# A change to a kernel

A Trainium2 kernel in raw Bass. Each change is traced through the code before it is run; then its result is given, and at the end why.

## The inputs

From the reference program:

~~~python
kernel_name = 'mk_lm_tower_d2_tok_ids512_r4_5a3b27'
~~~

The reference program's inputs, by name, type and shape:

~~~text
x: int32 [1, 2048]
L0_tok_conv_w: float32 [128, 8000, 3]
L0_attn_g: float32 [128]
L0_attn_W1: float32 [128, 128]
L0_attn_b1: float32 [128]
L0_attn_W2: float32 [128, 128]
L0_attn_b2: float32 [128]
L0_attn_dw_w: float32 [128, 128, 9]
L0_attn_dw_b: float32 [128]
L0_attn_pw_w: float32 [128, 128, 1]
L0_attn_pw_b: float32 [128]
L0_attn_Wi: float32 [128, 128]
L0_attn_bi: float32 [128]
L0_attn_Wr: float32 [128, 128]
L0_attn_br: float32 [128]
L0_attn_lam: float32 [128]
L0_attn_Wm1: float32 [128, 512]
L0_attn_bm1: float32 [512]
L0_attn_Wm2: float32 [512, 128]
L0_attn_bm2: float32 [128]
L0_ffn_Wg: float32 [128, 8]
L0_ffn_W1: float32 [8, 128, 128]
L0_ffn_b1: float32 [8, 128]
L0_ffn_W2: float32 [8, 128, 128]
L0_ffn_b2: float32 [8, 128]
L0_ffn_gamma: float32 [8, 128]
L0_ffn_beta: float32 [8, 128]
L1_attn_A: float32 [64, 64]
L1_attn_Bm: float32 [64, 128]
L1_attn_Cm: float32 [128, 64]
L1_attn_Dm: float32 [128, 128]
L1_attn_Wi: float32 [128, 128]
L1_attn_bi: float32 [128]
L1_attn_Wo: float32 [128, 128]
L1_attn_bo: float32 [128]
L1_attn_gamma: float32 [128]
L1_attn_beta: float32 [128]
L1_ffn_gate_w: float32 [16, 128]
L1_ffn_re_w1: float32 [16, 128, 512]
L1_ffn_re_b1: float32 [16, 512]
L1_ffn_re_w2: float32 [16, 512, 128]
L1_ffn_re_b2: float32 [16, 128]
L1_ffn_se_w1: float32 [2, 128, 512]
L1_ffn_se_b1: float32 [2, 512]
L1_ffn_se_w2: float32 [2, 512, 128]
L1_ffn_se_b2: float32 [2, 128]
~~~

## The kernel

This version passes the check below. Parts that the changes do not touch are left out, as marked.

~~~python
from contextlib import ExitStack
import concourse.bass as bass
from concourse import mybir
F32 = mybir.dt.float32
I32 = mybir.dt.int32
BF16 = mybir.dt.bfloat16
U32 = mybir.dt.uint32
ALU = mybir.AluOpType
ACT = mybir.ActivationFunctionType
AX = mybir.AxisListType
P = 128
T = 2048
NT = T // P
GT = 4
NG = NT // GT
GC = GT * P
# ... lines 17 to 20 left out
E0 = 8
E1 = 16
TOP1 = 4
SHARED = 2
ES = E1 + SHARED
FC = 4
# ... lines 27 to 34 left out
ROW_BM2, ROW_BI, ROW_BO, ROW_B2, ROW_GAMMA = 0, 1, 2, 3, 3 + E0
ROWS = 3 + 2 * E0
FH = FC * P
XRING = 8
# ... lines 39 to 46 stand in the diff
        self.at = {key: n for n, key in enumerate(keys)}
        assert len(self.at) == len(keys)
        self.filled = ctx.enter_context(nc.semaphore(f"{name}_filled"))
        self.emptied = ctx.enter_context(nc.semaphore(f"{name}_emptied"))
        self.issued = 0
    def fill(self, pe, key):
        n = self.at[key]
        assert n == self.issued, (key, n, self.issued)
        self.issued += 1
        if n >= 2:
            pe.wait_ge(self.emptied, n - 1)
        return self.banks[n % 2]
    def full(self, eng, key):
        n = self.at[key]
        eng.wait_ge(self.filled, n + 1)
        return self.banks[n % 2]
    def taken(self, eng, key):
# ... lines 64 to 70 stand in the diff
        def sem(name):
            return ctx.enter_context(nc.semaphore(name))
# ... lines 73 to 91 left out
        w_b2 = sb("w_b2", [ES, P])
        w_sh1 = w_e1[:].rearrange("p e d -> p (e d)").rearrange("p (e f) -> p e f", e=SHARED)
        w_sh2 = w_e2[:].rearrange("p e d -> p (e d)").rearrange("p (e f) -> p e f", e=SHARED)
# ... lines 95 to 102 stand in the diff
        def spread_row(at, n=1):
            return row[:, at * P:(at + n) * P]
        tok = sb("tok", [P, NT + 2], I32)
        work = sb("work", [P, 8192])
# ... lines 107 to 114 stand in the diff
        gl, lx, rg, ig = (early[:, n, :] for n in range(4))
        late = sb("late", [P, 2, T])
        ra, rb = (late[:, n, :] for n in range(2))
        zc = sb("zc", [P, 2, GC])
        sq = sb("sq", [P, 2, GC])
# ... lines 120 to 131 left out
        comb = sb("comb", [P, NT, ES])
# ... lines 133 to 135 left out
        ss = sb("ss", [P, NT, E0])
        sc = sb("sc", [P, NT, E0])
# ... lines 138 to 142 left out
        woC = sb("woC", [NS, P])
        woD = sb("woD", [P, P])
# ... lines 145 to 151 stand in the diff
        cnt = sb("cnt", [P, 6, E1])
        cnt_i = sb("cnt_i", [P, E1], I32)
        slot_f = sb("slot_f", [P, TOP1, NT])
        slot = sb("slot", [P, TOP1, NT], I32)
# ... lines 156 to 161 stand in the diff
        hpre = zc
        hT = sq[:].rearrange("p n (f c) -> p n f c", c=P)
        pst = ctx.enter_context(nc.psum_tensor("pst", [P, 8, GC], F32))
        bank = [pst[:, b, :] for b in range(8)]
        G, I = range(NG), range(NT)
# ... lines 167 to 177 stand in the diff
        mv_keys += [("l1", g) for g in G] + [(w, c) for c in G for w in ("z", "lx")]
        mv_keys += [("wm1", g, m) for g in G for m in range(MULT)]
        mv_keys += [("state", i) for i in I] + [("carry", k) for k in range(SCAN_LEVELS)]
        mq = BankQueue(nc, ctx, "for_dve", bank[4:6], mv_keys)
# ... lines 182 to 189 stand in the diff
        ld_ssm = sem("ld_ssm")
        ld_attn = sem("ld_attn")
        ld_moe = sem("ld_moe")
        ld_rows = sem("ld_rows")
# ... lines 194 to 212 stand in the diff
        dve_step = sem("dve_step")
# ... lines 214 to 216 left out
        x_ready = sem("x_ready")
# ... lines 218 to 231 left out
        y0_ready = sem("y0_ready")
        sq0_ready = sem("sq0_ready")
        ss0_ready = sem("ss0_ready")
        sd0_ready = sem("sd0_ready")
        v0_ready = sem("v0_ready")
        moe_ready = sem("moe_ready")
        hb_ready = sem("hb_ready")
# ... lines 239 to 241 left out
        comb1_ready = sem("comb1_ready")
# ... lines 243 to 245 left out
        V_A, V_C, V_D, V_U, V_E = (NG * n for n in range(5))
# ... lines 247 to 258 stand in the diff
                    step(u, k)
            for u in range(XRING * full, RT):
                step(u, 0)
        block = ctx.enter_context(nc.Block())
        @block.sync
        def _(sp):
            sp.dma_start(tok[:], ids).then_inc(ld_ids, 16)
            for dst, src in ((w_a, ssm_a), (w_c, ssm_c), (w_d, ssm_d), (w_oT, ssm_woT), (w_bT, ssm_bT),
                             (w_iT, ssm_wiT)):
                sp.dma_start(dst[:], src).then_inc(ld_ssm, 16)
# ... lines 269 to 275 stand in the diff
            sp.dma_start(w_m2[:], wm2).then_inc(ld_attn, 16)
            sp.dma_start(row[:], rows.partition_broadcast(P)).then_inc(ld_rows, 16)
# ... lines 278 to 309 stand in the diff
                    sp.wait_ge(ry_filled, RT)
                sp.dma_start(sum_in[a], sums_dram[a][0:T, :].rearrange("(p i) d -> p (i d)", i=NT)
                             ).then_inc(ld_sum[a], 16)
            sp.wait_ge(total_ready, 1)
            sp.dma_start(out[0].rearrange("(p i) d -> p i d", i=NT), h[:]).then_inc(out_done, 16)
            sp.wait_ge(out_done, 16)
        @block.gpsimd
        def _(pool):
            steps = [0]
            def link(ins):
                steps[0] += 1
                ins.then_inc(pool_step, 1)
                pool.wait_ge(pool_step, steps[0])
# ... lines 323 to 325 left out
            for j in range(NT + 2):
                n = P - 1 if j == NT + 1 else P
                g = max(0, min((j - 2) // GT, NG - 1))
                pool.indirect_dma_start(
                    out=gathered[0:n, j, :], out_offset=None, in_=table,
                    in_offset=bass.IndirectOffsetOnAxis(ap=tok[0:n, j:j + 1], axis=0)).then_inc(emb[g], 16)
            pool.wait_ge(ld_rows, 16)
            for g in G:
                s = slice(g * GT, (g + 1) * GT)
                pool.wait_ge(x1_ready, g + 1)
                link(nc.gpsimd.tensor_tensor(h[:, s, :], h[:, s, :], skip[:, s, :], ALU.add))
# ... lines 337 to 382 stand in the diff
                s = slice(g * GT, (g + 1) * GT)
# ... lines 384 to 386 left out
                nc.scalar.activation(std[:, s], mv[:, s, 1], ACT.Sqrt, bias=eps_ln).then_inc(std_ready, 1)
# ... lines 388 to 432 left out
            for g in G:
                for m in range(MULT):
# ... lines 435 to 438 left out
                    nc.scalar.activation(zc[:, n % 2, :], src, ACT.Gelu,
                                         bias=column(f"bm1_{m}")).then_inc(gelu_ready, 1)
# ... lines 441 to 449 left out
            def hidden0(g):
                if g >= 2:
                    act.wait_ge(tm.filled, tm.at[("y0", (g - 1) * GT - 1, 1)] + 1)
                for e in range(E0):
                    src = ma.full(act, ("hid0", g, e))
                    nc.scalar.activation(hid0[:, g % 2, e, :], src, ACT.Relu,
# ... lines 456 to 469 stand in the diff
            for g in G:
                if g + 1 < NG:
# ... lines 472 to 478 stand in the diff
                take_xT("xT_d", g)
# ... lines 480 to 487 left out
            act.wait_ge(exp1_dve, 1)
# ... lines 489 to 508 stand in the diff
                if n < 0 or n >= RT:
                    return
                at = k * XRING + n
                act.wait_ge(rt_filled, at + 1)
                e = act.value_load(expert_of[0:1, bass.ds(at, 1)], min_val=0, max_val=E1 - 1)
                for f in range(FC):
                    ins = nc.scalar.activation(hT[:, n % 2, f, :], bank[4 + n % 2][:, f * P:(f + 1) * P],
                                               ACT.Gelu, bias=b1T[:, bass.ds(e * FC + f, 1)])
                ins.then_inc(rt_emptied, 1)
            routed_steps(act, step)
        @block.vector
        def _(dve):
            steps = [0]
            def mark(ins):
                steps[0] += 1
                ins.then_inc(dve_step, 1)
            def settle():
                dve.wait_ge(dve_step, steps[0])
            def link(ins):
                mark(ins)
                settle()
            def stats(src, g):
                for i in range(g * GT, (g + 1) * GT):
                    ins = nc.vector.bn_stats(bn[:, i, :], src[:, i, :])
                link(ins)
                for i in range(g * GT, (g + 1) * GT):
                    ins = nc.vector.bn_aggr(mv[:, i, :], bn[:, i, :])
                ins.then_inc(var_ready, 1)
            def normalise(src, dst, first, g, scale=None, signal=True):
# ... lines 538 to 545 left out
                if signal:
                    ins.then_inc(x_ready, 1)
                else:
                    mark(ins)
# ... lines 550 to 559 stand in the diff
            link(nc.vector.memset(comb[:, :, E1:ES], 1.0 / SHARED))
            dve.wait_ge(ld_const, 64)
# ... lines 562 to 564 left out
            nc.vector.tensor_scalar(lamv[:, 0:1], lamv[:, 11:12], -1.0, None, ALU.mult).then_inc(lam_dve, 1)
# ... lines 566 to 709 left out
            dve.sem_inc(comb0_ready, 1)
            for g in G:
                s = slice(g * GT, (g + 1) * GT)
# ... lines 713 to 759 stand in the diff
                s = slice(g * GT, (g + 1) * GT)
                src = tm.full(dve, ("hm", g)).rearrange("p (i f) -> p i f", i=GT)
                nc.vector.tensor_tensor(skip[:, s, :], src,
                                        spread_row(ROW_BI).unsqueeze(1).to_broadcast([P, GT, P]),
                                        ALU.add).then_inc(tm.emptied, 1)
# ... lines 765 to 774 left out
            for k in range(SCAN_LEVELS):
                w = P - 2 ** k
                src = mq.full(dve, ("carry", k))
                nc.vector.tensor_tensor(carry[:, 1 + 2 ** k:P + 1], carry[:, 1 + 2 ** k:P + 1],
                                        src[0:NS, 0:w], ALU.add).then_inc(mq.emptied, 1)
                mq.taken(dve, ("carry", k))
            for g in G:
                s = slice(g * GT, (g + 1) * GT)
                dve.wait_ge(h2_base, g + 1)
                src = tm.full(dve, ("y_ssm", g)).rearrange("p (i f) -> p i f", i=GT)
                nc.vector.tensor_tensor(h[:, s, :], src, h[:, s, :], ALU.add).then_inc(tm.emptied, 1)
                tm.taken(dve, ("y_ssm", g))
                stats(h, g)
            for g in G:
                normalise(h, xn, V_E, g)
            for g in G:
                src = tm.full(dve, ("logit1", g))[:, 0:GT * E1].rearrange("p (i e) -> p i e", i=GT)
                nc.vector.tensor_copy(lg1[:, g * GT:(g + 1) * GT, :], src).then_inc(tm.emptied, 1)
# ... lines 793 to 817 left out
            comb1 = comb[:, :, 0:E1]
# ... lines 819 to 829 stand in the diff
            nc.vector.tensor_scalar(cnt[:, 0, :], src[:, NT * E1:NT * E1 + E1], float(P - 1), None,
                                    ALU.add).then_inc(tm.emptied, 1)
# ... lines 832 to 840 left out
            for k in range(TOP1):
# ... lines 842 to 871 stand in the diff
                if 0 <= n < RT:
                    dve.wait_ge(rh_filled, n + 1 + k * XRING)
                    nc.vector.tensor_copy(hpre[:, n % 2, :], bank[2 + n % 2]).then_inc(rh_emptied, 1)
                n = s
                if n >= 0:
                    a = n % NACC
                    e = dve.value_load(expert_of[0:1, bass.ds(n + k * XRING, 1)], min_val=0, max_val=E1 - 1)
                    dve.wait_ge(ry_filled, n + 1 + k * XRING)
                    if n >= NACC or not isinstance(k, int):
                        dve.wait_ge(summed[a], 16 * (n // NACC + k * (XRING // NACC)))
# ... lines 882 to 888 stand in the diff
                ins = nc.vector.tensor_tensor(total, total, sum_in[a], ALU.add)
# ... lines 890 to 894 left out
        def _(pe):
            def mm(out_, lhsT, rhs, start=True, stop=True):
                return nc.tensor.matmul(out_, lhsT, rhs, start=start, stop=stop)
# ... lines 898 to 974 left out
            def combine_transposed(key, n, ready):
                pe.wait_ge(ready, 1)
                for g in G:
                    dst = tr.fill(pe, (key, g))
                    for j in range(GT):
                        ins = nc.tensor.transpose(dst[0:n, j * P:(j + 1) * P], comb[:, g * GT + j, 0:n], ident[:])
                    ins.then_inc(tr.filled, 1)
            def weighted_rows(key, ckey, n, w):
                for g in G:
                    tr.taken(pe, (ckey, g))
                    dst = tm.fill(pe, (key, g))
                    for j in range(GT):
                        i = g * GT + j
                        ins = mm(dst[:, j * P:(j + 1) * P], combT[0:n, i * P:(i + 1) * P], w[:])
                    ins.then_inc(tm.filled, 1)
# ... lines 990 to 1047 left out
            for g in G:
                tr.taken(pe, ("xT_e", g))
                dst = tm.fill(pe, ("logit1", g))
                for j in range(GT):
# ... lines 1052 to 1100 stand in the diff
                n = s + 2
                if 0 <= n < RT:
                    e = expert(n, k)
                    pe.wait_ge(rx_emptied, n + 1 + k * XRING)
# ... lines 1105 to 1124 left out
def kernel(**inputs):
# ... lines 1126 to 1136 left out
    cols += [x["L1_attn_gamma"], x["L1_attn_beta"]] + list(x["L0_ffn_b1"])
    rows = [x["L0_attn_bm2"], x["L1_attn_bi"], x["L1_attn_bo"], *x["L0_ffn_b2"], *x["L0_ffn_gamma"]]
# ... lines 1139 to 1147 stand in the diff
    ids[:-1, NT + 1] = ids[1:, 1]
    arrays = {
# ... lines 1150 to 1170 left out
        "ffn_w1": c(w1.transpose(1, 0, 2)),
        "ffn_w2": c(w2.reshape(ES, FC, P, P).transpose(2, 0, 1, 3).reshape(P, ES, FH)),
# ... lines 1173 to 1185 stand in the diff
    r = run_bass_kernel_spmd(nc, [{f"in_{k}": a for k, a in arrays.items()}], core_ids=[0])
    return r.results[0]["out"]
~~~

## The check

Each version is built for the chip and then run in the instruction-level simulator with its race detector on. The run must end, and the outputs must be finite and agree with the reference within bounds. A version can fail by a data race, a semaphore race, a deadlock, NaN or inf, wrong values, a read of memory that it has not written, or a refusal by the build. The simulator fills memory that was never written with NaN and refuses most reads of bytes that still belong to an earlier tile.

## Change 1, to the kernel above

~~~diff
--- before.py
+++ after.py
@@ -39,8 +39,9 @@
 NACC = 4
 RT = -(-(T * TOP1 // P + E1 - 1) // XRING) * XRING
 LEAD = 3
-R_ID, R_COMB = P, P + 1
-RW = P + 1 + E1
+GLEAD = 5
+R_COMB = P
+RW = P + E1
 class BankQueue:
     def __init__(self, nc, ctx, name, banks, keys):
         self.banks = banks
@@ -64,7 +65,7 @@
         eng.wait_ge(self.emptied, self.at[key] + 1)
 def lm_tower_kernel(nc, ids, table, consts, cols, rows, attn_w, dw_w, wm1, wm2, moe_wg, moe_w1, moe_w2,
                     moe_beta, ssm_a, ssm_bT, ssm_c, ssm_d, ssm_wiT, ssm_woT, gate_wT, ffn_w1, ffn_w2, ffn_b1, ffn_b2,
-                    consts_bf, consts_i, tile_ids, slots_dram, sums_dram, out):
+                    consts_bf, slot_consts, rows_dram, sums_dram, out):
     with ExitStack() as ctx:
         def sb(name, shape, dt=F32):
             return ctx.enter_context(nc.sbuf_tensor(f"sb_{name}", shape, dt))
@@ -95,8 +96,9 @@
         b1T = sb("b1T", [P, ES * FC])
         tri = sb("tri", [P, P], BF16)
         ones = sb("ones", [P, P], BF16)
-        token_id = sb("token_id", [P, NT + 1], I32)
-        tile_no = sb("tile_no", [1, RT])
+        numbers = sb("numbers", [P, NT + 1 + P + RT])
+        id1, spare1 = numbers[:, 0:NT], numbers[:, NT:NT + 1]
+        pos_no, tile_no = numbers[:, NT + 1:NT + 1 + P], numbers[:, NT + 1 + P:]
         def column(name):
             n = COLS.index(name)
             return col[:, n:n + 1]
@@ -107,8 +109,8 @@
         gathered = work[:, 0:(NT + 2) * TAPS0 * P].rearrange("p (j c) -> p j c", c=TAPS0 * P)
         h = sb("h", [P, NT, P])
         skip = sb("skip", [P, NT, P])
-        slot_row = sb("slot_row", [P, NT, RW])
-        xn = slot_row[:, :, 0:P]
+        x_row = sb("x_row", [P, NT, RW])
+        xn = x_row[:, :, 0:P]
         xT = sb("xT", [P, NT * P])
         lpad = sb("lpad", [P, T + 2 * HALO])
         early = sb("early", [P, 4, T])
@@ -145,7 +147,7 @@
         qT = area_q[0:NS, :].rearrange("s (i c) -> s i c", c=P)
         st = area_st[0:NS, :].rearrange("s (i c) -> s i c", c=P)
         carry = sb("carry", [NS, P + 1])
-        blank = sb("blank", [P, P + RW])
+        blank = sb("blank", [P, RW])
         choice = area_st[:, 0:TOP1 * NT * E1].rearrange("p (k i e) -> p k i e", k=TOP1, i=NT)
         chosen = sb("chosen", [P, NT, E1], BF16)
         rank = area_st[:, TOP1 * NT * E1:(TOP1 + 1) * NT * E1].rearrange("p (i e) -> p i e", i=NT)
@@ -156,6 +158,15 @@
         past = area_pow[0:1, 0:RT * E1].rearrange("p (t e) -> p t e", e=E1)
         expert_f = sb("expert_f", [1, RT])
         expert_of = sb("expert_of", [1, RT], I32)
+        spos = sb("spos", [P, TOP1, NT])
+        stile = sb("stile", [P, TOP1, NT])
+        slot_bits = sb("slot_bits", [P, TOP1, NT], I32)
+        pos_hot = skip[:].rearrange("p (n k) c -> p n k c", k=TOP1)
+        tile_hot = lpad[:, 0:4 * TOP1 * RT].rearrange("p (n k c) -> p n k c", n=4, k=TOP1)
+        list_f = sb("list_f", [P, RT])
+        unused = sb("unused", [P, RT])
+        slot_list = sb("slot_list", [P, RT], I32)
+        ids_in = sb("ids_in", [P, XRING], I32)
         xin = area_q[:, 0:XRING * RW].rearrange("p (n c) -> p n c", c=RW)
         xinT = area_q[:, XRING * RW:XRING * RW + 2 * P].rearrange("p (n c) -> p n c", c=P)
         yout = area_q[:, XRING * RW + 2 * P:XRING * RW + (2 + NACC) * P].rearrange("p (n c) -> p n c", c=P)
@@ -167,11 +178,11 @@
         tr = BankQueue(nc, ctx, "transposed", bank[0:2],
                        [("xT_a", g) for g in G] + [("xT_b", g) for g in G] + [("xT_c", g) for g in G]
                        + [("combT0", g) for g in G] + [("xT_d", g) for g in G] + [("uT", g) for g in G]
-                       + [("xT_e", g) for g in G] + [("combT1", g) for g in G])
+                       + [("xT_e", g) for g in G] + [("list",)] + [("combT1", g) for g in G])
         ma = BankQueue(nc, ctx, "for_act", bank[2:4],
                        [("l2", g) for g in G] + [(w, c) for c in G for w in ("r", "i")]
                        + [("hid0", g, e) for g in G for e in range(E0)]
-                       + [("hid1", e, g, f) for e in range(SHARED) for g in G for f in range(FC)])
+                       + [("hid1", g, e, f) for g in G for e in range(SHARED) for f in range(FC)])
         mv_keys = [("woC",), ("woD",)]
         for i in range(NT):
             mv_keys += [("q", i)] + ([("pow", i)] if i < POW_LEVELS else [])
@@ -182,8 +193,8 @@
         tm_keys = [("pT", g) for g in G] + [("out0", g) for g in G] + [("logit0", g) for g in G]
         tm_keys += [("beta0", g) for g in G] + [("y0", i, half) for i in I for half in range(2)]
         tm_keys += [("hm", g) for g in G] + [("y_ssm", g) for g in G] + [("logit1", g) for g in G]
-        tm_keys += [("rank",)] + [("b2", g) for g in G]
-        tm_keys += [("y1", e, g) for e in range(SHARED) for g in G]
+        tm_keys += [("y1", 0), ("rank",), ("y1", 1), ("y1", 2), ("y1", 3)]
+        tm_keys += [("b2", g) for g in G]
         tm = BankQueue(nc, ctx, "token_major", bank[6:8], tm_keys)
         ld_const = sem("ld_const")
         ld_ids = sem("ld_ids")
@@ -194,19 +205,26 @@
         ld_shared = sem("ld_shared")
         ld_w1 = sem("ld_w1")
         ld_w2 = sem("ld_w2")
-        ld_slot = [sem(f"ld_slot{n}") for n in range(XRING)]
+        gathered_in = [sem(f"gathered_in{n}") for n in range(XRING)]
         blank_ready = sem("blank_ready")
         blank_stored = sem("blank_stored")
+        rows_ready = sem("rows_ready")
+        rows_stored = sem("rows_stored")
+        pos_ready = sem("pos_ready")
+        pos_hot_ready = sem("pos_hot_ready")
+        tile_hot_ready = sem("tile_hot_ready")
+        list_done = sem("list_done")
+        ids_ready = sem("ids_ready")
         chosen_ready = sem("chosen_ready")
         slot_ready = sem("slot_ready")
-        dispatched = sem("dispatched")
         rx_filled, rx_emptied = sem("rx_filled"), sem("rx_emptied")
         rh_filled, rh_emptied = sem("rh_filled"), sem("rh_emptied")
         rt_filled, rt_emptied = sem("rt_filled"), sem("rt_emptied")
         ry_filled, ry_emptied = sem("ry_filled"), sem("ry_emptied")
         summed = [sem(f"summed{a}") for a in range(NACC)]
         ld_sum = [sem(f"ld_sum{a}") for a in range(NACC)]
-        add_started = sem("add_started")
+        dma_started = sem("dma_started")
+        hid1_used = sem("hid1_used")
         total_ready = sem("total_ready")
         emb = [sem(f"emb{g}") for g in G]
         gate0 = sem("gate0")
@@ -247,12 +265,17 @@
         hid0 = work[:, 0:2 * E0 * GC].rearrange("p (s e c) -> p s e c", s=2, e=E0)
         hidm = work[:, 0:2 * MULT * GC].rearrange("p (s e c) -> p s e c", s=2, e=MULT)
         hid1 = late[:].rearrange("p s (e c) -> p s e c", e=FC)
+        YR = 8
+        def y_of(n):
+            return early[:, 0:2, :].rearrange("p a (n c) -> p (a n) c", c=GC)[:, n % YR, :]
+        def z_of(n):
+            return early[:, 2:4, :].rearrange("p a (n c) -> p (a n) c", c=GC)[:, n % YR, :]
         w_e1_all = early[:].rearrange("p a c -> p (a c)")
         w_e2_all = work
         sum_in = [skip[:].rearrange("p i d -> p (i d)"), xT[:], lpad[:, 0:T], ra]
-        def routed_steps(eng, step):
-            full = (RT - LEAD) // XRING
-            for u in range(-LEAD, XRING):
+        def routed_steps(eng, step, lead=LEAD):
+            full = (RT - GLEAD - 1) // XRING
+            for u in range(-lead, XRING):
                 step(u, 0)
             with eng.Fori(1, full) as k:
                 for u in range(XRING):
@@ -269,7 +292,7 @@
             sp.dma_start(ident[:], consts[:, 0:P]).then_inc(ld_const, 16)
             sp.dma_start(iota[:], consts[:, P:P + E1]).then_inc(ld_const, 16)
             sp.dma_start(col[:], cols).then_inc(ld_const, 16)
-            sp.dma_start(token_id[:], consts_i).then_inc(ld_const, 16)
+            sp.dma_start(numbers[:], slot_consts).then_inc(ld_const, 16)
             sp.dma_start(w_attn[:], attn_w).then_inc(ld_attn, 16)
             sp.dma_start(w_dw[:], dw_w).then_inc(ld_attn, 16)
             sp.dma_start(w_m1[:], wm1).then_inc(ld_attn, 16)
@@ -278,32 +301,23 @@
             for dst, src in ((w_g0, moe_wg), (w_e1, moe_w1), (w_e2, moe_w2), (w_beta, moe_beta),
                              (w_g1, gate_wT), (w_b2, ffn_b2)):
                 sp.dma_start(dst[:], src).then_inc(ld_moe, 16)
-            for dst, src in ((b1T, ffn_b1), (tri, consts_bf[:, 0:P]), (ones, consts_bf[:, P:2 * P]),
-                             (tile_no, tile_ids)):
+            for dst, src in ((b1T, ffn_b1), (tri, consts_bf[:, 0:P]), (ones, consts_bf[:, P:2 * P])):
                 sp.dma_start(dst[:], src).then_inc(ld_shared, 16)
-            sp.wait_ge(blank_ready, 2)
-            sp.dma_start(slots_dram.rearrange("(n p) c -> p n c", p=P),
-                         blank[:, P:].unsqueeze(1).to_broadcast([P, RT, RW])).then_inc(blank_stored, 16)
+            sp.wait_ge(blank_ready, 1)
+            sp.wait_ge(x_ready, NG)
+            sp.dma_start(rows_dram[T:T + P, :], blank[:]).then_inc(blank_stored, 16)
             for a in range(NACC):
                 sp.dma_start(sums_dram[a].rearrange("(n p) c -> p n c", p=P),
                              blank[:, 0:P].unsqueeze(1).to_broadcast([P, NT + 1, P])).then_inc(blank_stored, 16)
-            sp.wait_ge(tm.filled, tm.at[("pT", NG - 1)] + 1)
-            sp.dma_start(w_e1_all, ffn_w1[:, 0:E1, :].rearrange("p e f -> p (e f)")).then_inc(ld_w1, 16)
             sp.wait_ge(tm.filled, tm.at[("y0", NT - 1, 1)] + 1)
             sp.dma_start(w_sh1[:], ffn_w1[:, E1:ES, :]).then_inc(ld_shared, 16)
             sp.dma_start(w_sh2[:], ffn_w2[:, E1:ES, :]).then_inc(ld_shared, 16)
             sp.dma_start(w_e2_all[:], ffn_w2[:, 0:E1, :].rearrange("p e f -> p (e f)")).then_inc(ld_w2, 16)
-            sp.wait_ge(dispatched, 16 * NT * TOP1)
-            def load(n, k):
-                if n >= XRING or not isinstance(k, int):
-                    sp.wait_ge(summed[n % NACC], 16 * (n // NACC - 1 + k * (XRING // NACC)))
-                sp.dma_start(xin[:, n % XRING, :],
-                             slots_dram[bass.ds((k * XRING + n) * P, P), :]).then_inc(ld_slot[n % XRING], 16)
-            for n in range(XRING):
-                load(n, 0)
-            with sp.Fori(1, RT // XRING) as k:
-                for n in range(XRING):
-                    load(n, k)
+            sp.wait_ge(moe_ready, NT)
+            sp.dma_start(w_e1_all, ffn_w1[:, 0:E1, :].rearrange("p e f -> p (e f)")).then_inc(ld_w1, 16)
+            sp.wait_ge(rows_ready, 1)
+            sp.dma_start(rows_dram[0:T, :].rearrange("(p i) c -> p (i c)", i=NT),
+                         x_row[:].rearrange("p i c -> p (i c)")).then_inc(rows_stored, 16)
             for a in range(NACC):
                 sp.wait_ge(summed[a], 16 * (RT // NACC))
                 if a == 0:
@@ -337,46 +351,53 @@
                 nc.gpsimd.tensor_tensor(
                     h[:, s, :], h[:, s, :],
                     spread_row(ROW_BM2).unsqueeze(1).to_broadcast([P, GT, P]), ALU.add).then_inc(base_ready, 1)
-            for i in I:
-                for half in range(2):
-                    n = 2 * i + half
-                    pool.wait_ge(v0_ready, n + 1)
-                    v = rb[:, (n % 4) * GC:(n % 4 + 1) * GC]
-                    link(nc.gpsimd.tensor_tensor(v, v, spread_row(ROW_GAMMA + 4 * half, 4), ALU.mult))
-                    link(nc.gpsimd.tensor_tensor(v[:, 0:2 * P], v[:, 0:2 * P], v[:, 2 * P:4 * P], ALU.add))
-                    link(nc.gpsimd.tensor_tensor(v[:, 0:P], v[:, 0:P], v[:, P:2 * P], ALU.add))
-                    if n == 0:
-                        pool.wait_ge(hb_ready, NG)
-                    nc.gpsimd.tensor_tensor(h[:, i, :], h[:, i, :], v[:, 0:P], ALU.add).then_inc(moe_ready, 1)
-                    pool.wait_ge(moe_ready, n + 1)
+            for n in range(2 * NT):
+                pool.wait_ge(y0_ready, n + 1)
+                if n >= YR:
+                    pool.wait_ge(moe_ready, (n - YR) // 2 + 1)
+                nc.gpsimd.tensor_tensor(z_of(n), y_of(n), spread_row(ROW_GAMMA + 4 * (n % 2), 4),
+                                        ALU.mult).then_inc(v0_ready, 1)
             for g in G:
                 s = slice(g * GT, (g + 1) * GT)
                 pool.wait_ge(x_ready, X_D + g + 1)
                 nc.gpsimd.tensor_tensor(
                     h[:, s, :], h[:, s, :],
                     spread_row(ROW_BO).unsqueeze(1).to_broadcast([P, GT, P]), ALU.add).then_inc(h2_base, 1)
+            pool.wait_ge(pos_ready, 1)
+            for i in I:
+                if i >= 4:
+                    pool.wait_ge(list_done, i - 3)
+                for k in range(TOP1):
+                    ins = nc.gpsimd.tensor_scalar(tile_hot[:, i % 4, k, :], tile_no, stile[:, k, i:i + 1],
+                                                  id1[:, i:i + 1], ALU.is_equal, ALU.mult)
+                ins.then_inc(tile_hot_ready, 1)
+            pool.wait_ge(rows_stored, 16)
             pool.wait_ge(blank_stored, 16 * (1 + NACC))
-            pool.wait_ge(slot_ready, 1)
-            for i in I:
-                for k in range(TOP1):
-                    pool.indirect_dma_start(
-                        out=slots_dram, out_offset=bass.IndirectOffsetOnAxis(ap=slot[:, k, i:i + 1], axis=0),
-                        in_=slot_row[:, i, :], in_offset=None).then_inc(dispatched, 16)
+            def gather_rows(n, k):
+                pool.wait_ge(ids_ready, n + 1 + k * XRING)
+                if n >= XRING or not isinstance(k, int):
+                    pool.wait_ge(ry_emptied, n + 1 - XRING + k * XRING)
+                pool.sem_inc(dma_started, 1)
+                pool.indirect_dma_start(
+                    out=xin[:, n % XRING, :], out_offset=None, in_=rows_dram,
+                    in_offset=bass.IndirectOffsetOnAxis(ap=ids_in[:, n % XRING:n % XRING + 1], axis=0)
+                    ).then_inc(gathered_in[n % XRING], 16)
             def add_rows(n, k):
                 a = n % NACC
                 pool.wait_ge(ry_emptied, n + 1 + k * XRING)
                 if n >= NACC or not isinstance(k, int):
                     pool.wait_ge(summed[a], 16 * (n // NACC + k * (XRING // NACC)))
-                pool.sem_inc(add_started, 1)
+                pool.sem_inc(dma_started, 1)
                 pool.indirect_dma_start(
                     out=sums_dram[a],
-                    out_offset=bass.IndirectOffsetOnAxis(ap=xin[:, n % XRING, R_ID:R_ID + 1].bitcast(I32), axis=0),
+                    out_offset=bass.IndirectOffsetOnAxis(ap=ids_in[:, n % XRING:n % XRING + 1], axis=0),
                     in_=yout[:, a, :], in_offset=None, compute_op=ALU.add).then_inc(summed[a], 16)
-            for n in range(XRING):
-                add_rows(n, 0)
-            with pool.Fori(1, RT // XRING) as k:
-                for n in range(XRING):
-                    add_rows(n, k)
+            def step(s, k):
+                if s + GLEAD < RT and s + GLEAD >= 0:
+                    gather_rows(s + GLEAD, k)
+                if s >= 0:
+                    add_rows(s, k)
+            routed_steps(pool, step, GLEAD)
         @block.scalar
         def _(act):
             def root(first, g):
@@ -456,14 +477,14 @@
                                          bias=column(f"moe_b1_{e}")).then_inc(ma.emptied, 1)
             def squares(i):
                 for half in range(2):
-                    n = 2 * i + half
-                    act.wait_ge(y0_ready, n + 1)
-                    if n >= 2:
-                        act.wait_ge(ss0_ready, n - 1)
-                    nc.scalar.activation(sq[:, n % 2, :], ra[:, (n % 4) * GC:(n % 4 + 1) * GC],
-                                         ACT.Square).then_inc(sq0_ready, 1)
-            def deviation(i):
-                act.wait_ge(ss0_ready, 2 * i + 2)
+                    act.wait_ge(y0_ready, 2 * i + half + 1)
+                    y = y_of(2 * i + half)
+                    for q in range(4):
+                        e = 4 * half + q
+                        ins = nc.scalar.activation(sq[:, half, q * P:(q + 1) * P], y[:, q * P:(q + 1) * P],
+                                                   ACT.Square, accum_out=ss[:, i, e:e + 1])
+                ins.then_inc(sq0_ready, 1)
+                act.wait_ge(sq0_ready, i + 1)
                 nc.scalar.activation(ss[:, i, :], ss[:, i, :], ACT.Sqrt, scale=1.0 / P,
                                      bias=eps_ln).then_inc(sd0_ready, 1)
             hidden0(0)
@@ -472,7 +493,6 @@
                     hidden0(g + 1)
                 for i in range(g * GT, (g + 1) * GT):
                     squares(i)
-                    deviation(i)
             for g in G:
                 root(V_D, g)
             for g in G:
@@ -489,20 +509,22 @@
             nc.scalar.activation(lg1[:], lg1[:], ACT.Exp).then_inc(exp1_act, 1)
             act.wait_ge(exp1_dve, 2)
             nc.scalar.activation(top[:, :, 0:TOP1], top[:, :, 0:TOP1], ACT.Exp).then_inc(exp1_act, 1)
+            act.wait_ge(ld_shared, 80)
+            for g in G:
+                for e in range(SHARED):
+                    n = g * SHARED + e
+                    if n >= 2:
+                        act.wait_ge(hid1_used, n - 1)
+                    for f in range(FC):
+                        b = (E1 + e) * FC + f
+                        src = ma.full(act, ("hid1", g, e, f))
+                        nc.scalar.activation(hid1[:, n % 2, f, :], src, ACT.Gelu,
+                                             bias=b1T[:, b:b + 1]).then_inc(ma.emptied, 1)
+            src = tr.full(act, ("list",))
+            nc.scalar.copy(list_f[:], src[:, 0:RT]).then_inc(tr.emptied, 1)
             for g in G:
                 src = tr.full(act, ("combT1", g))
                 nc.scalar.copy(combT[:, g * GC:(g + 1) * GC], src[0:ES, :]).then_inc(tr.emptied, 1)
-            act.wait_ge(ld_shared, 96)
-            for e in range(SHARED):
-                for g in G:
-                    n = e * NG + g
-                    if n >= 2:
-                        act.wait_ge(tm.filled, tm.at[("y1", 0, 0)] + n - 1)
-                    for f in range(FC):
-                        b = (E1 + e) * FC + f
-                        src = ma.full(act, ("hid1", e, g, f))
-                        nc.scalar.activation(hid1[:, n % 2, f, :], src, ACT.Gelu,
-                                             bias=b1T[:, b:b + 1]).then_inc(ma.emptied, 1)
             act.wait_ge(slot_ready, 1)
             def step(s, k):
                 n = s + 1
@@ -550,10 +572,7 @@
             def copy_out(queue, key, dst, rows=P, width=GC):
                 src = queue.full(dve, key)
                 nc.vector.tensor_copy(dst, src[0:rows, 0:width]).then_inc(queue.emptied, 1)
-            dve.wait_ge(blank_ready, 1)
             dve.wait_ge(ld_const, 64)
-            nc.vector.tensor_copy(blank[:, P + R_ID:P + R_ID + 1].bitcast(I32),
-                                  token_id[:, NT:NT + 1]).then_inc(blank_ready, 1)
             mark(nc.vector.memset(lpad[:, 0:HALO], 0.0))
             mark(nc.vector.memset(lpad[:, HALO + T:], 0.0))
             mark(nc.vector.memset(carry[:, 0:1], 0.0))
@@ -713,47 +732,37 @@
                 src = tm.full(dve, ("beta0", g)).rearrange("p (i f) -> p i f", i=GT)
                 nc.vector.tensor_tensor(h[:, s, :], src, h[:, s, :], ALU.add).then_inc(tm.emptied, 1)
             tm.taken(dve, ("beta0", NG - 1))
-            dve.sem_inc(hb_ready, NG)
-            def y_of(n):
-                return ra[:, (n % 4) * GC:(n % 4 + 1) * GC]
             def take_y(n):
+                if n >= YR:
+                    dve.wait_ge(sd0_ready, (n - YR) // 2 + 1)
+                    dve.wait_ge(v0_ready, n - YR + 1)
                 src = tm.full(dve, ("y0", n // 2, n % 2))
                 nc.vector.tensor_tensor(y_of(n), src, spread_row(ROW_B2 + 4 * (n % 2), 4),
                                         ALU.add).then_inc(tm.emptied, 1)
                 tm.taken(dve, ("y0", n // 2, n % 2))
                 dve.sem_inc(y0_ready, 1)
-            def sum_squares(n):
-                dve.wait_ge(sq0_ready, n + 1)
-                nc.vector.tensor_reduce(ss[:, n // 2, 4 * (n % 2):4 * (n % 2) + 4],
-                                        sq[:, n % 2, :].rearrange("p (e d) -> p e d", e=4), AX.X,
-                                        ALU.add).then_inc(ss0_ready, 1)
-            def scale_tile(i):
-                dve.wait_ge(sd0_ready, i + 1)
-                link(nc.vector.reciprocal(sc[:, i, :], ss[:, i, :]))
-                link(nc.vector.tensor_tensor(sc[:, i, :], sc[:, i, :], comb[:, i, 0:E0], ALU.mult))
-                for half in range(2):
-                    n = 2 * i + half
-                    if n >= 4:
-                        dve.wait_ge(moe_ready, n - 3)
-                    nc.vector.tensor_tensor(
-                        rb[:, (n % 4) * GC:(n % 4 + 1) * GC].rearrange("p (e d) -> p e d", e=4),
-                        y_of(n).rearrange("p (e d) -> p e d", e=4),
-                        sc[:, i, 4 * half:4 * half + 4].unsqueeze(2).to_broadcast([P, 4, P]),
-                        ALU.mult).then_inc(v0_ready, 1)
-            for i in range(NT + 1):
+            def add_tiles(i):
+                dve.wait_ge(sd0_ready, i + 2)
+                dve.wait_ge(v0_ready, 2 * (i + 2))
+                link(nc.vector.reciprocal(sc[:, i:i + 2, :], ss[:, i:i + 2, :]))
+                link(nc.vector.tensor_tensor(sc[:, i:i + 2, :], sc[:, i:i + 2, :], comb[:, i:i + 2, 0:E0], ALU.mult))
+                for e in range(E0):
+                    for t in (i, i + 1):
+                        z = z_of(2 * t + e // 4)[:, (e % 4) * P:(e % 4 + 1) * P]
+                        if e:
+                            dve.wait_ge(dve_step, steps[0] - 1)
+                        mark(nc.vector.scalar_tensor_tensor(out=h[:, t, :], in0=z, scalar=sc[:, t, e:e + 1],
+                                                            in1=h[:, t, :], op0=ALU.mult, op1=ALU.add))
+                settle()
+                dve.sem_inc(moe_ready, 2)
+            for i in range(0, NT + 2, 2):
                 if i < NT:
-                    if i >= 2:
-                        dve.wait_ge(v0_ready, 2 * (i - 1))
-                    take_y(2 * i)
-                    take_y(2 * i + 1)
-                if i >= 1:
-                    scale_tile(i - 1)
-                if i < NT:
-                    sum_squares(2 * i)
-                    sum_squares(2 * i + 1)
-            for g in G:
-                dve.wait_ge(moe_ready, 2 * GT * (g + 1))
-                stats(h, g)
+                    for n in range(2 * i, 2 * i + 4):
+                        take_y(n)
+                if i >= 2:
+                    add_tiles(i - 2)
+                    if i % GT == 0:
+                        stats(h, i // GT - 1)
             for g in G:
                 normalise(h, xn, V_D, g)
             for g in G:
@@ -819,11 +828,15 @@
             for k in range(TOP1):
                 one_hot(comb1, hot[:], k, top[:, :, k:k + 1], E1, choice[:, k])
             dve.sem_inc(comb1_ready, 1)
+            def take_shared(g):
+                s = slice(g * GT, (g + 1) * GT)
+                src = tm.full(dve, ("y1", g)).rearrange("p (i f) -> p i f", i=GT)
+                nc.vector.scalar_tensor_tensor(out=h[:, s, :], in0=src, scalar=1.0 / SHARED, in1=h[:, s, :],
+                                               op0=ALU.mult, op1=ALU.add).then_inc(tm.emptied, 1)
             link(nc.vector.tensor_tensor(hot[:], choice[:, 0], choice[:, 1], ALU.add))
             link(nc.vector.tensor_tensor(hot[:], hot[:], choice[:, 2], ALU.add))
             nc.vector.tensor_tensor(chosen[:], hot[:], choice[:, 3], ALU.add).then_inc(chosen_ready, 1)
-            mark(nc.vector.tensor_copy(slot_row[:, :, R_COMB:], comb[:, :, 0:E1]))
-            mark(nc.vector.tensor_copy(slot_row[:, :, R_ID:R_ID + 1].bitcast(I32), token_id[:, 0:NT].unsqueeze(2)))
+            nc.vector.tensor_copy(x_row[:, :, R_COMB:], comb[:, :, 0:E1]).then_inc(rows_ready, 1)
             mark(nc.vector.memset(cnt[:, 5, :], 1.0))
             src = tm.full(dve, ("rank",))
             mark(nc.vector.tensor_copy(rank[:], src[:, 0:NT * E1].rearrange("p (i e) -> p i e", i=NT)))
@@ -842,30 +855,42 @@
                 mark(nc.vector.tensor_tensor(choice[:, k], choice[:, k], rank[:], ALU.mult))
             settle()
             link(nc.vector.tensor_reduce(slot_f[:], choice[:], AX.X, ALU.add))
-            mark(nc.vector.tensor_copy(slot[:], slot_f[:]))
-            link(nc.vector.tensor_tensor(past[:], tile_no[:].unsqueeze(2).to_broadcast([1, RT, E1]),
+            link(nc.vector.tensor_copy(slot[:], slot_f[:]))
+            link(nc.vector.tensor_scalar(slot_bits[:], slot[:], P.bit_length() - 1, None, ALU.arith_shift_right))
+            mark(nc.vector.tensor_copy(stile[:], slot_bits[:]))
+            settle()
+            nc.vector.scalar_tensor_tensor(out=spos[:], in0=stile[:], scalar=-float(P), in1=slot_f[:],
+                                           op0=ALU.mult, op1=ALU.add).then_inc(pos_ready, 1)
+            dve.wait_ge(pos_ready, 1)
+            for i in I:
+                if i >= 4:
+                    dve.wait_ge(list_done, i - 3)
+                for k in range(TOP1):
+                    ins = nc.vector.tensor_scalar(pos_hot[:, i % 4, k, :], pos_no, spos[:, k, i:i + 1], None,
+                                                  ALU.is_equal)
+                ins.then_inc(pos_hot_ready, 1)
+                if i in (3, 11):
+                    take_shared(i // 8)
+            take_shared(2)
+            link(nc.vector.tensor_tensor(past[:], tile_no[0:1, :].unsqueeze(2).to_broadcast([1, RT, E1]),
                                          cnt[0:1, 2, :].unsqueeze(1).to_broadcast([1, RT, E1]), ALU.is_ge))
             link(nc.vector.tensor_reduce(expert_f[:], past[:], AX.X, ALU.add))
-            nc.vector.tensor_scalar(expert_of[:], expert_f[:], float(E1 - 1), None,
-                                    ALU.min).then_inc(slot_ready, 1)
+            link(nc.vector.tensor_scalar(expert_of[:], expert_f[:], float(E1 - 1), None, ALU.min))
+            tr.taken(dve, ("list",))
+            link(nc.vector.tensor_scalar(unused[:], list_f[:], 0.0, spare1, ALU.is_equal, ALU.mult))
+            link(nc.vector.scalar_tensor_tensor(out=list_f[:], in0=list_f[:], scalar=-1.0, in1=unused[:],
+                                                op0=ALU.add, op1=ALU.add))
+            nc.vector.tensor_copy(slot_list[:], list_f[:]).then_inc(slot_ready, 1)
+            take_shared(3)
             for g in G:
                 s = slice(g * GT, (g + 1) * GT)
                 src = tm.full(dve, ("b2", g)).rearrange("p (i f) -> p i f", i=GT)
                 nc.vector.tensor_tensor(h[:, s, :], src, h[:, s, :], ALU.add).then_inc(tm.emptied, 1)
-            for e in range(SHARED):
-                for g in G:
-                    src = tm.full(dve, ("y1", e, g))
-                    n = tm.at[("y1", e, g)]
-                    dve.wait_ge(tm.emptied, n - NG + 1)
-                    for j in range(GT):
-                        i = g * GT + j
-                        ins = nc.vector.scalar_tensor_tensor(
-                            out=h[:, i, :], in0=src[:, j * P:(j + 1) * P], scalar=1.0 / SHARED,
-                            in1=h[:, i, :], op0=ALU.mult, op1=ALU.add)
-                    ins.then_inc(tm.emptied, 1)
+            tm.taken(dve, ("b2", NG - 1))
+            dve.wait_ge(slot_ready, 1)
             def step(s, k):
                 n = s + LEAD
-                if n < RT:
+                if 0 <= n < RT:
                     dve.wait_ge(rx_filled, n + 1 + k * XRING)
                     nc.vector.tensor_copy(xinT[:, n % 2, :], bank[n % 2][:, 0:P]).then_inc(rx_emptied, 1)
                 n = s + 2
@@ -882,7 +907,13 @@
                     nc.vector.tensor_scalar(yout[:, a, :], bank[6 + n % 2][:, 0:P],
                                             xin[:, n % XRING, bass.ds(e + R_COMB, 1)], None,
                                             ALU.mult).then_inc(ry_emptied, 1)
-            routed_steps(dve, step)
+                n = s + GLEAD + 1
+                if n < RT:
+                    if n >= XRING or not isinstance(k, int):
+                        dve.wait_ge(summed[n % NACC], 16 * (n // NACC - 1 + k * (XRING // NACC)))
+                    nc.vector.tensor_copy(ids_in[:, n % XRING:n % XRING + 1],
+                                          slot_list[:, bass.ds(n + k * XRING, 1)]).then_inc(ids_ready, 1)
+            routed_steps(dve, step, GLEAD + 1)
             total = h[:].rearrange("p i d -> p (i d)")
             for a in range(NACC):
                 dve.wait_ge(ld_sum[a], 16)
@@ -1052,49 +1083,73 @@
                     i = g * GT + j
                     ins = mm(dst[:, j * E1:(j + 1) * E1], xT[:, i * P:(i + 1) * P], w_g1[:])
                 ins.then_inc(tm.filled, 1)
-            combine_transposed("combT1", ES, comb1_ready)
-            pe.wait_ge(chosen_ready, 1)
-            pe.wait_ge(ld_shared, 96)
-            dst = tm.fill(pe, ("rank",))
-            mm(dst[:, 0:NT * E1], tri[:], chosen[:].rearrange("p i e -> p (i e)"), True, False)
-            for d in range(1, NT):
-                mm(dst[:, d * E1:NT * E1], ones[:], chosen[:, 0:NT - d, :].rearrange("p i e -> p (i e)"),
-                   False, d == NT - 1)
-            for i in I:
-                ins = mm(dst[:, NT * E1:(NT + 1) * E1], ones[:], chosen[:, i, :], i == 0, i == NT - 1)
-            ins.then_inc(tm.filled, 1)
-            weighted_rows("b2", "combT1", ES, w_b2)
-            def hidden1(e, g):
+            def hidden1(g, e):
                 for f in range(FC):
-                    mm(ma.fill(pe, ("hid1", e, g, f)), w_sh1[:, e, f * P:(f + 1) * P],
+                    mm(ma.fill(pe, ("hid1", g, e, f)), w_sh1[:, e, f * P:(f + 1) * P],
                        xT[:, g * GC:(g + 1) * GC]).then_inc(ma.filled, 1)
+            def ranks():
+                pe.wait_ge(chosen_ready, 1)
+                dst = tm.fill(pe, ("rank",))
+                mm(dst[:, 0:NT * E1], tri[:], chosen[:].rearrange("p i e -> p (i e)"), True, False)
+                for d in range(1, NT):
+                    mm(dst[:, d * E1:NT * E1], ones[:], chosen[:, 0:NT - d, :].rearrange("p i e -> p (i e)"),
+                       False, d == NT - 1)
+                for i in I:
+                    ins = mm(dst[:, NT * E1:(NT + 1) * E1], ones[:], chosen[:, i, :], i == 0, i == NT - 1)
+                ins.then_inc(tm.filled, 1)
+            def list_tiles(lo, hi):
+                for i in range(lo, hi):
+                    dst = tr.fill(pe, ("list",)) if i == 0 else tr.banks[tr.at[("list",)] % 2]
+                    pe.wait_ge(pos_hot_ready, i + 1)
+                    pe.wait_ge(tile_hot_ready, i + 1)
+                    for k in range(TOP1):
+                        ins = mm(dst[:, 0:RT], pos_hot[:, i % 4, k, :], tile_hot[:, i % 4, k, :],
+                                 i == 0 and k == 0, i == NT - 1 and k == TOP1 - 1)
+                    ins.then_inc(tr.filled if i == NT - 1 else list_done, 1)
+            pe.wait_ge(ld_shared, 80)
             hidden1(0, 0)
-            for e in range(SHARED):
-                for g in G:
-                    n = e * NG + g
+            for g in G:
+                dst = tm.fill(pe, ("y1", g))
+                for e in range(SHARED):
+                    n = g * SHARED + e
                     if n + 1 < SHARED * NG:
-                        hidden1((n + 1) // NG, (n + 1) % NG)
-                    ma.taken(pe, ("hid1", e, g, FC - 1))
-                    dst = tm.fill(pe, ("y1", e, g))
+                        hidden1((n + 1) // SHARED, (n + 1) % SHARED)
+                    ma.taken(pe, ("hid1", g, e, FC - 1))
                     for j in range(GT):
                         for f in range(FC):
-                            ins = mm(dst[:, j * P:(j + 1) * P], hid1[:, n % 2, f, j * P:(j + 1) * P],
-                                     w_sh2[:, e, f * P:(f + 1) * P], f == 0, f == FC - 1)
-                    ins.then_inc(tm.filled, 1)
+                            ins = nc.tensor.matmul(
+                                dst[:, j * P:(j + 1) * P], hid1[:, n % 2, f, j * P:(j + 1) * P],
+                                w_sh2[:, e, f * P:(f + 1) * P], start=(e == 0 and j == 0 and f == 0),
+                                stop=(e == SHARED - 1 and j == GT - 1 and f == FC - 1), skip_group_check=True)
+                    if e < SHARED - 1:
+                        ins.then_inc(hid1_used, 1)
+                ins.then_inc(tm.filled, 1)
+                if g == 0:
+                    ranks()
+                if g == 1:
+                    list_tiles(0, 6)
+                if g == 2:
+                    list_tiles(6, NT)
+            combine_transposed("combT1", ES, comb1_ready)
+            weighted_rows("b2", "combT1", ES, w_b2)
             for q in (tr, ma, mq, tm):
                 pe.wait_ge(q.emptied, len(q.at))
             pe.wait_ge(ld_w1, 16)
             pe.wait_ge(ld_w2, 16)
             pe.wait_ge(slot_ready, 1)
+            loaded = {}
             def expert(n, k):
-                return pe.value_load(expert_of[0:1, bass.ds(n + k * XRING, 1)], min_val=0, max_val=E1 - 1)
+                if (n, id(k)) not in loaded:
+                    loaded[n, id(k)] = pe.value_load(expert_of[0:1, bass.ds(n + k * XRING, 1)],
+                                                     min_val=0, max_val=E1 - 1)
+                return loaded[n, id(k)]
             def free(emptied, n, k):
                 if n >= 2 or not isinstance(k, int):
                     pe.wait_ge(emptied, n - 1 + k * XRING)
             def step(s, k):
                 n = s + LEAD
                 if n < RT:
-                    pe.wait_ge(ld_slot[n % XRING], 16 * (n // XRING + 1 + k))
+                    pe.wait_ge(gathered_in[n % XRING], 16 * (n // XRING + 1 + k))
                     free(rx_emptied, n, k)
                     nc.tensor.transpose(bank[n % 2][:, 0:P], xin[:, n % XRING, 0:P],
                                         ident[:]).then_inc(rx_filled, 1)
@@ -1139,9 +1194,8 @@
     w1 = np.concatenate([x["L1_ffn_re_w1"], x["L1_ffn_se_w1"]])
     w2 = np.concatenate([x["L1_ffn_re_w2"], x["L1_ffn_se_w2"]])
     b1 = np.concatenate([x["L1_ffn_re_b1"], x["L1_ffn_se_b1"]])
-    token_id = np.zeros((P, NT + 1), np.int32)
-    token_id[:, :NT] = np.arange(T).reshape(P, NT)
-    token_id[:, NT] = T + np.arange(P)
+    numbers = np.concatenate([np.arange(T).reshape(P, NT) + 1, T + 1 + np.arange(P)[:, None],
+                              np.tile(np.arange(P), (P, 1)), np.tile(np.arange(RT), (P, 1))], axis=1)
     ids = np.zeros((P, NT + 2), x["x"].dtype)
     ids[:, 1:NT + 1] = x["x"].reshape(P, NT)
     ids[1:, 0] = ids[:-1, NT]
@@ -1173,13 +1227,12 @@
         "ffn_b1": c(b1.reshape(ES * FC, P).T),
         "ffn_b2": c(np.concatenate([x["L1_ffn_re_b2"], x["L1_ffn_se_b2"]])),
         "consts_bf": np.concatenate([np.triu(np.ones((P, P)), 1), np.ones((P, P))], axis=1).astype(ml_dtypes.bfloat16),
-        "consts_i": token_id,
-        "tile_ids": np.arange(RT, dtype=np.float32)[None],
+        "slot_consts": numbers.astype(np.float32),
     }
     nc = bacc.Bacc("TRN2", target_bir_lowering=False, num_devices=1)
     args = [nc.dram_tensor(f"in_{k}", a.shape, mybir.dt.from_np(a.dtype), kind="ExternalInput").ap()
             for k, a in arrays.items()]
-    args.append(nc.dram_tensor("slots", (RT * P, RW), F32, kind="Internal").ap())
+    args.append(nc.dram_tensor("rows", (T + P, RW), F32, kind="Internal").ap())
     args.append([nc.dram_tensor(f"sums{a}", (T + P, P), F32, kind="Internal").ap() for a in range(NACC)])
     args.append(nc.dram_tensor("out", (1, T, P), F32, kind="ExternalOutput").ap())
     lm_tower_kernel(nc, *args)
~~~

### Trace

1. Hunks in order.
- Constants: GLEAD=5, RW=P+E1, R_ID removed. `numbers` replaces token_id and tile_no. `x_row` replaces slot_row. `blank` becomes [P, RW].
- New scratch: spos, stile, slot_bits, list_f, unused, slot_list, ids_in; pos_hot over `skip`, tile_hot over `lpad`.
- Queues: `("list",)` in tr; hid1 key order (g, e, f); tm keys become y1 0, rank, y1 1, y1 2, y1 3, then b2.
- Semaphores: gathered_in, rows_*, pos_*, tile_hot_ready, list_done, ids_ready, hid1_used, dma_started.
- y_of/z_of rings over `early`; routed_steps takes a lead.
- SP: blank store, later w_e1 load, row store; slot loads removed.
- Pool: layer 0 multiply, tile_hot, gathers and adds. ACT: squares with accum_out, hid1 order, list copy.
- DVE: add_tiles, pos_hot, take_shared, ids_in. PE: interleaved y1, ranks, list_tiles; cached expert loads. Host: numbers, rows_dram.

2. Constants. RT = ceil(79/8)*8 = 80. `full = (80-5-1)//8 = 9`, so the loop runs k = 1..8 and the tail u = 72..79. DVE's last looped list index is 7+6+64 = 77, and the tail writes 78 and 79. The pool's last looped gather is 76, followed by 77..79. These counts agree.

3. Load counts. ld_const still has four DMAs (64). ld_shared has 3+2 DMAs, hence 80, and both waits say 80.

4. Layer 0 rings. Does y_of(8) overwrite y_of(0) early? take_y(8) waits `sd0_ready >= 1` and `v0_ready >= 1`, so ACT and Pool have read it. z_of(8) waits `moe_ready >= 1`, which add_tiles(0) gives after settle. In add_tiles, two tiles alternate, and waiting on `steps[0] - 1` covers the previous write of the same tile. w_e1_all lands on `early` after `moe_ready >= 16`, past the last reads.

5. Token list values. id1 is token+1; a used entry gives id1-1, an empty one -1+T+1+p = T+p, inside rows_dram's T+P rows and distinct per partition. The shift is 7 for P=128, so spos = slot - 128*stile. These hold.

6. Routed ring. ids_in of n is rewritten at n+8 after `summed >= 16*((n+8)//4-1)`, meaning add n landed. Gather n waits `ry_emptied >= n-7`, so DVE has finished the old xin slot. DVE step s writes ids s+6; Pool's gather s+5 needs DVE step s-1 only. No cycle appears. The expert cache is keyed by the loop object and loaded inside the same iteration before reuse.

7. tm banks. Keys before y1 number 4+4+4+4+32+4+4+4 = 60. So y1 0 is n=60 (bank 6), rank is n=61 (bank 7), y1 1 is n=62 (bank 6). `fill` for n=62 does `pe.wait_ge(self.emptied, n - 1)`, which is 61. Which instruction makes it 61?

8. DVE's order after logit1 (emptied = 60): it takes rank first. `nc.vector.tensor_scalar(cnt[:, 0, :], src[:, NT * E1:...` carries `.then_inc(tm.emptied, 1)`, giving 61. y1 0 is read only by `take_shared(i // 8)` at i=3, after the slot arithmetic and four pos_hot trips. So the count of 61 comes from rank in bank 7, while bank 6 still holds unread y1 0.

9. Does another wait hold PE? After `ranks()`, g=1 fills bank 6, then its matmuls wait only on ma.fill and `ma.taken(pe, ("hid1", 1, 0, 3))`, both ACT releases. ACT waits on hid1_used, a PE semaphore. pos_hot_ready is waited for only in list_tiles, after y1 1 is issued. Nothing orders PE's y1 1 writes after DVE's read of y1 0. `tm.full(dve, ("y1", 0))` asks filled >= 61 only, already met. The first matmul has start=True at bank 6, so y1 0 is replaced. The Trainium skill's PSUM page also makes simultaneous TensorE-write and VectorE-read of one bank and quadrant a hardware error.

10. Can the unprinted lines close it? They are unchanged lines of the older version, and take_shared is a new name whose calls all appear in the diff. None precedes the rank release.

11. hid1_used. It is incremented only under `if e < SHARED - 1`, so at PE n=0, 2, 4, 6. ACT waits `hid1_used >= n - 1`: n=2 needs 1 (given by PE n=0), n=3 needs 2 (given by PE n=2), n=4 needs 3, but only PE n=4 gives the third. PE n=4 first does `ma.taken(pe, ("hid1", 2, 0, 3))`, which needs ACT n=4. That is a certain cycle at g=2.

12. Which is met first? PE completes y1 1 (n=2 and 3) and list_tiles(0, 6) before g=2. DVE reaches i=3 with nothing depending on g=2, since its first list_done wait is at i=4. So both racing accesses execute before the engines drain into the hang.

13. Remaining tm pairs. y1 2 (n=63, bank 7) waits 62, meaning rank and y1 0 taken. y1 3 waits 63, after take_shared(1). These order correctly.

14. Weighing. Two faults stand. The bank 6 overwrite is unordered on every schedule, and both of its accesses run before the stall; the ACT/PE cycle at n=4 follows and would be the result if the race went unreported. The forecast is a data race in PSUM on y1 0 against y1 1, with deadlock as the runner-up.

Verdict before the run: it fails with a data race (chance of passing: 3 in 100).

### Result

The version deadlocked.

~~~text
DeadlockException: Deadlock detected!
simulate(): machine quiescent with 64 timeline(s) still parked — deadlock:
  core 0 I-1181: parked on SemWait { wait: SyncWait { sync_type: semaphore, id: 153, ant_name: Some("hid1_used"), wait_mode: sem_ge_imm, wait_value: Some(2), wait_reg: None }, receive_overhead_ns: 4 }
  core 0 I-278: parked on SemWait { wait: SyncWait { sync_type: semaphore, id: 129, ant_name: Some("pos_ready"), wait_mode: sem_ge_imm, wait_value: Some(1), wait_reg: None }, receive_overhead_ns: 35 }
  core 0 I-3666: parked on SemWait { wait: SyncWait { sync_type: semaphore, id: 107, ant_name: Some("token_major_emptied"), wait_mode: sem_ge_imm, wait_value: Some(62), wait_reg: None }, receive_overhead_ns: 7 }
[cut]
~~~

## Trying a fix

Step 11 saw the short `hid1_used` count but placed the stall too late. PE gives 1 at n=0 and none at n=1; ACT n=3 waits for 2, so `hidden1(1, 1)` gets no bank for f=2 and PE never reaches n=2's increment. Separately, the wait for 62 on `token_major_emptied` is likely DVE's `tm.taken` of `rank` in left-out lines: logit1 leaves 60, rank gives 61, and `take_shared(0)` stands behind that wait. Pool's `pos_ready` wait follows. The list is cut. ACT must wait for n-2 itself: `hid1_used` for e=0, y1's `tm.filled` for e=1. DVE must take y1 0 before rank, in key order, which also closes step 8's overwrite; changing only the wait would not.

~~~diff
--- before.py
+++ after.py
@@ -515,5 +515,8 @@
                     n = g * SHARED + e
                     if n >= 2:
-                        act.wait_ge(hid1_used, n - 1)
+                        if e < SHARED - 1:
+                            act.wait_ge(hid1_used, g)
+                        else:
+                            act.wait_ge(tm.filled, tm.at[("y1", g - 1)] + 1)
                     for f in range(FC):
                         b = (E1 + e) * FC + f
@@ -839,4 +842,5 @@
             nc.vector.tensor_copy(x_row[:, :, R_COMB:], comb[:, :, 0:E1]).then_inc(rows_ready, 1)
             mark(nc.vector.memset(cnt[:, 5, :], 1.0))
+            take_shared(0)
             src = tm.full(dve, ("rank",))
             mark(nc.vector.tensor_copy(rank[:], src[:, 0:NT * E1].rearrange("p (i e) -> p i e", i=NT)))
@@ -870,6 +874,6 @@
                                                   ALU.is_equal)
                 ins.then_inc(pos_hot_ready, 1)
-                if i in (3, 11):
-                    take_shared(i // 8)
+                if i == 11:
+                    take_shared(1)
             take_shared(2)
             link(nc.vector.tensor_tensor(past[:], tile_no[0:1, :].unsqueeze(2).to_broadcast([1, RT, E1]),
~~~

ACT n=3 now waits for `tm.filled` 61, which PE n=1 gives before `hidden1(1, 1)`. Taking y1 0 makes `emptied` 61 and rank makes it 62, so y1 1 refills bank 6 only after its read. PE's y1 0 needs nothing that DVE does later, so the earlier take adds no cycle. `take_shared(1)` at i=11 still precedes y1 3's wait for 63. The risk is a fault in the routed loop, which this run never reached. Chance of passing: 77 in 100.

The patched version passed the check.

The pass confirms that the ACT waits and the earlier `take_shared(0)` together are enough; neither was run alone, and the patched version was not run on a chip. That the wait for 62 is `tm.taken` of rank stays a guess at left-out lines. The patch cures the fault. DVE's take of y1 0 no longer falls among the pos_hot trips, and rank's take now waits for y1 0.

## Why change 1 failed

Two rules decide the case. A wait on a reused buffer needs a signal that is ordered after the buffer's last use and that can come without the work which the wait holds back. The earlier kernel had that: every y1 trip incremented `tm.filled`, which ACT counted.

A `BankQueue` counts releases, not keys, so a reader has to take keys in list order. There DVE took rank, b2 and y1 in that order.

A chip would hang too (not run): the debugging page of the Trainium skill lists unsatisfiable semaphore waits as a cause.

The trace in hindsight. Step 11 found the right semaphore but cleared the fatal trip: "n=3 needs 2 (given by PE n=2)". It did not check what PE n = 2 runs first. The cycle closes at g = 1, not at g = 2.

Step 12 is then false: "PE completes y1 1 (n=2 and 3) and list_tiles(0, 6) before g=2". PE stalls before the first y1 1 matmul, so the second write to bank 6 never executes. Step 9 named `hid1_used` but did not follow it, so its "y1 0 is replaced" does not happen in this run. Step 12's claim "DVE reaches i=3 with nothing depending on g=2" fails too: DVE increments `pos_ready` before its pos_hot loop, and Pool is still parked on it, so DVE's read of y1 0 is not reached either. Step 10 looked in the unprinted lines only for a wait that would prevent the race, where a wait that stops DVE likely stands. Step 14 ranked the race first on these errors.

The count in steps 7 and 8 is sound: rank's release lets PE past its y1 1 fill while y1 0 is unread. No run shows that race. The patched version does not have it: DVE takes y1 0 before rank, so the count of 61 now means that y1 0 was taken.

To carry over. When a per-trip wait moves to a semaphore that only some trips increment, match each wait value to the exact trip that supplies it, and list what that engine must do first, including fills issued one trip ahead into a two-bank queue. When a queue's key order changes, check that its reader takes the keys in the same order. Rank a race before a hang only after showing both accesses are reached.
